# A change to a kernel

A Trainium2 kernel in raw Bass. Each change is traced through the code before it is run; then its result is given, and at the end why.

## The inputs

The reference program's inputs, by name, type and shape:

~~~text
x: float32 [8, 128, 512]
itok_B_0_7: int32 [8]
condB_codebook: float32 [8]
itok_B_2_6: int32 [8]
itok_B_3_7: int32 [8]
L0_cond_W: float32 [512, 512]
L0_cond_Wr: float32 [8, 512]
L0_cond_A: float32 [8, 16, 512]
L0_cond_B: float32 [8, 512, 16]
L1_cond_weight: float32 [512, 512]
L1_cond_scale_log: float32 [512, 4, 1]
L1_cond_lora_A: float32 [64, 512]
L1_cond_lora_B: float32 [512, 64]
L2_cond_W_gate: float32 [1376, 512]
L2_cond_W_up: float32 [1376, 512]
L2_cond_W_down: float32 [512, 1376]
L2_cond_A_gate: float32 [1, 16, 16, 512]
L2_cond_B_gate: float32 [1, 16, 1376, 16]
L2_cond_A_up: float32 [1, 16, 16, 512]
L2_cond_B_up: float32 [1, 16, 1376, 16]
L2_cond_A_down: float32 [1, 16, 16, 1376]
L2_cond_B_down: float32 [1, 16, 512, 16]
L3_cond_A: float32 [8, 512, 16]
L3_cond_B: float32 [8, 16, 512]
~~~

## The kernel

This version passes the check below. Parts that the changes do not touch are left out, as marked.

~~~python
from contextlib import ExitStack
import concourse.bass as bass
from concourse import mybir
ALU = mybir.AluOpType
ACT = mybir.ActivationFunctionType
AX_X = mybir.AxisListType.X
F32 = mybir.dt.float32
F32R = mybir.dt.float32r
I32 = mybir.dt.int32
P = 128
D = 512
KC = D // P
NB = 8
BT = 128
TOK = NB * BT
H = TOK // 2
HB = NB // 2
E = 8
R = 16
R1 = 64
NCB = 8
F = 1376
NJ = -(-F // P)
FP = NJ * P
AW = E * R + E
G4 = 4
PR = 2 * R
UNITS = 2 * NJ
GATE, UP, TDOWN, SPARE, DOWN = 0, 1, 2, 3, 4
def program(nc, t):
    with ExitStack() as ctx:
        cursor = [-(-nc.sbuf_base // 64) * 64]
        def sb(name, shape, dt=F32, at=None):
            n = 4
            for s in shape[1:]:
                n *= s
            off = cursor[0] if at is None else at
            if at is None:
                cursor[0] += -(-n // 64) * 64
            return nc.alloc_sbuf_tensor_at(name, list(shape), dt, offset=off)
        def sem(name):
            return ctx.enter_context(nc.semaphore(name))
        ps = ctx.enter_context(nc.psum_tensor("ps", [P, 8, 512], F32))
        y = sb("y", [P, KC, TOK])
        y_hi = sb("y_hi", [P, KC, TOK], F32R)
        y_lo = sb("y_lo", [P, KC, TOK], F32R)
        aw = sb("aw", [P, KC, AW])
        consts = sb("consts", [P, P + H + 2 * E])
        ident = consts[:, 0:P]
        pair_mask = consts[:, P:P + H]
        e_iota = consts[:, P + H:P + H + E]
        e_rank = consts[:, P + H + E:P + H + 2 * E]
        lang_i = sb("lang_i", [P, NB], I32)
        lang_f = sb("lang_f", [P, NB])
        bias = sb("bias", [P, NB, E])
# ... lines 56 to 59 left out
        gated1 = sb("gated1", [P, HB, E, R])
        gh_hi = sb("gh_hi", [P, TOK], F32R)
        gh_lo = sb("gh_lo", [P, TOK], F32R)
        b0 = sb("b0", [P, D])
        b0_hi = sb("b0_hi", [P, D], F32R)
        b0_lo = sb("b0_lo", [P, D], F32R)
        lb1 = sb("lb1", [R1, D])
        la1 = sb("la1", [R1, D])
        slog = sb("slog", [P, KC * KC])
        scale = sb("scale", [P, KC * KC])
        rscale = sb("rscale", [P, KC * KC])
        cbk = sb("cbk", [P, NCB])
        cbt = sb("cbt", [P, 6, NCB])
        region = cursor[0]
# ... lines 74 to 77 left out
        region2 = cursor[0]
# ... lines 79 to 84 left out
        KB = 1024
        wgu_hi = sb("wgu_hi", [P, 2, 2, KC, P], F32R, at=region)
        wgu_lo = sb("wgu_lo", [P, 2, 2, KC, P], F32R, at=region + 8 * KB)
        wd_hi = sb("wd_hi", [P, 2, D], F32R, at=region + 16 * KB)
        wd_lo = sb("wd_lo", [P, 2, D], F32R, at=region + 20 * KB)
        bl = sb("bl", [P, 2, 2, 2, P], F32R, at=region + 24 * KB)
        ad = sb("ad", [P, 2, 2, 2 * PR], F32R, at=region + 28 * KB)
        act_hi = sb("act_hi", [P, 2, H], F32R, at=region2 + 16 * KB)
        act_lo = sb("act_lo", [P, 2, H], F32R, at=region2 + 20 * KB)
        act = sb("act", [P, 2, H], at=region2 + 24 * KB)
        silu_g = sb("silu_g", [P, 2, H], at=region2 + 28 * KB)
        tg = sb("tg", [P, 2, H], F32R, at=region2)
        tu = sb("tu", [P, 2, H], F32R, at=region2 + 4 * KB)
        td = sb("td", [P, H], F32R, at=region2 + 8 * KB)
        tm = sb("tm", [P, H], at=region2 + 10 * KB)
        t_hi = sb("t_hi", [P, H], F32R, at=region2 + 12 * KB)
        t_lo = sb("t_lo", [P, H], F32R, at=region2 + 14 * KB)
        wgu = sb("wgu", [P, 2, 2, KC, P])
        wd = sb("wd", [P, 2, D])
        blr = sb("blr", [P, 2, 2, 2, P])
        agr = sb("agr", [P, NB, KC, 2, R])
        ag = sb("ag", [P, 4, KC, 2, 2, 2, R], F32R)
        adr = sb("adr", [P, NB, NJ, R])
        bdr = sb("bdr", [P, 2, D])
        bd = sb("bd", [P, 4, D], F32R)
        a3r = sb("a3r", [P, 2, D])
        a3 = sb("a3", [P, 4, D], F32R)
        b3r = sb("b3r", [P, NB, KC, R])
        b3 = sb("b3", [P, 4, KC, 2, 2, R], F32R)
        idx = sb("idx", [1, 2 * NB], I32)
        assert cursor[0] <= nc.sbuf_usable_end
        ld_aw, ld_l1, ld_c, ld_small, ld_w1, ld_w0, ld_b0, ld_idx = (
            sem(n) for n in ("ld_aw", "ld_l1", "ld_c", "ld_small", "ld_w1", "ld_w0", "ld_b0", "ld_idx"))
        ld_x = [sem("ld_x0"), sem("ld_x1")]
        ld_ag, ld_ad, ld_b3 = sem("ld_ag"), sem("ld_ad"), sem("ld_b3")
        ld_bd, ld_a3 = sem("ld_bd"), sem("ld_a3")
        ld_wgu = [sem("ld_wgu0"), sem("ld_wgu1")]
        ld_wd = [sem("ld_wd0"), sem("ld_wd1")]
        ld_bl = [sem("ld_bl0"), sem("ld_bl1")]
        ld_t, ld_td, ld_t3, st_out = sem("ld_t"), sem("ld_td"), sem("ld_t3"), sem("st_out")
        s_delta, s_hlog, s_l0, s_ght, s_w1t, s_l1 = (
            sem(n) for n in ("s_delta", "s_hlog", "s_l0", "s_ght", "s_w1t", "s_l1"))
        s_ta, s_g, s_u, s_d, s_td, s_dn, s_t3, s_o3 = (
            sem(n) for n in ("s_ta", "s_g", "s_u", "s_d", "s_td", "s_dn", "s_t3", "s_o3"))
        a_dc, a_es, a_exp, a_yh, a_w0, a_b0, a_gh, a_w1t = (
            sem(n) for n in ("a_dc", "a_es", "a_exp", "a_yh", "a_w0", "a_b0", "a_gh", "a_w1t"))
        a_th, a_silu, a_ah, a_wg, a_wd, a_bl = (sem(n) for n in ("a_th", "a_silu", "a_ah", "a_wg", "a_wd", "a_bl"))
# ... lines 132 to 134 left out
        v_tm, v_tl, v_act, v_al, v_wg, v_wd, v_ad, v_bl, v_out = (
            sem(n) for n in ("v_tm", "v_tl", "v_act", "v_al", "v_wg", "v_wd", "v_ad", "v_bl", "v_out"))
        p_chain, p_n, p_w, p_ag, p_ad, p_bd, p_a3, p_b3 = (
            sem(n) for n in ("p_chain", "p_n", "p_w", "p_ag", "p_ad", "p_bd", "p_a3", "p_b3"))
        def half(h):
            return slice(h * H, (h + 1) * H)
        def ad_part(s, j, h, part):
            out = ad[:, s, :, part * PR:(part + 1) * PR].rearrange("p a (b r) -> p a b r", b=2)
            raw = adr[:, HB * h:HB * (h + 1), bass.ds(j, 1), :].rearrange("p (a b) j r -> p a b (j r)", b=2)
            return out, raw
        block = ctx.enter_context(nc.Block())
        @block.sync
        def _(sp):
            def chunks(ap):
                return ap.rearrange("(c p) n -> p c n", p=P)
# ... lines 150 to 170 left out
            def adapter2(b):
                return sp.value_load(idx[0:1, b:b + 1], min_val=0, max_val=15)
            def adapter3(b):
                return sp.value_load(idx[0:1, NB + b:NB + b + 1], min_val=0, max_val=7)
            def grouped(tile_ap, b2):
                return [tile_ap[g * PR + b2 * R:g * PR + b2 * R + R] for g in range(G4)]
            def load_a(b):
                i2 = adapter2(b)
                sp.dma_start(agr[:, b], t["agu"][bass.ds(i2, 1)].rearrange("a p n -> (a p) n")).then_inc(ld_ag, 16)
                sp.dma_start(adr[:, b], t["ad"][bass.ds(i2, 1)].rearrange("a p n -> (a p) n")).then_inc(ld_ad, 16)
            def load_b3(b):
                i3 = adapter3(b)
                sp.dma_start(b3r[:, b], t["b3"][bass.ds(i3, 1)].rearrange("a p n -> (a p) n")).then_inc(ld_b3, 16)
            def load_bd_a3(h):
                if h == 1:
                    sp.wait_ge(p_bd, 1)
                    sp.wait_ge(p_a3, 1)
                for b in range(HB):
                    i2 = adapter2(HB * h + b)
                    i3 = adapter3(HB * h + b)
                    for dst in grouped(bdr[:, b // 2], b % 2):
                        sp.dma_start(dst, t["bd"][bass.ds(i2, 1)].rearrange("a r n -> (a r) n")).then_inc(ld_bd, 16)
                    for dst in grouped(a3r[:, b // 2], b % 2):
                        sp.dma_start(dst, t["a3"][bass.ds(i3, 1)].rearrange("a r n -> (a r) n")).then_inc(ld_a3, 16)
            def load_wgu(j, q, s, h):
                if not (isinstance(q, int) and q == 0):
                    sp.wait_ge(a_wg, 2 * q + s - 1)
                    sp.wait_ge(v_wg, 2 * q + s - 1)
                    sp.wait_ge(v_bl, 2 * q + s - 1)
                sp.dma_start(wgu[:, s], t["wgu"][bass.ds(j, 1)].rearrange("j p n -> (j p) n")).then_inc(ld_wgu[s], 16)
                for b in range(HB):
                    for dst in grouped(blr[:, s, b // 2], b % 2):
                        sp.dma_start(dst, t["bgu"][bass.ds(bl_idx[HB * h + b], 1), bass.ds(j, 1)]
                                     .rearrange("a j r n -> (a j r) n")).then_inc(ld_bl[s], 16)
            def load_wd(j, q, s):
                if not (isinstance(q, int) and q == 0):
                    sp.wait_ge(a_wd, 2 * q + s - 1)
                    sp.wait_ge(v_wd, 2 * q + s - 1)
                sp.dma_start(wd[:, s], t["wd"][bass.ds(j, 1)].rearrange("j p n -> (j p) n")).then_inc(ld_wd[s], 16)
# ... lines 210 to 242 left out
        def _(pe):
            def three(out, w_hi, w_lo, r_hi, r_lo, start, stop):
                nc.tensor.matmul(out, w_hi, r_hi, start=start, stop=False, skip_group_check=True)
                nc.tensor.matmul(out, w_hi, r_lo, start=False, stop=False, skip_group_check=True)
                return nc.tensor.matmul(out, w_lo, r_hi, start=False, stop=stop, skip_group_check=True)
            def y_ready(group):
                pe.wait_ge(a_yh, KC * (group + 1))
                pe.wait_ge(v_yl, KC * (group + 1))
# ... lines 251 to 263 left out
            def l0_base(h, o):
                for c in range(KC):
                    three(ps[:, 4 * h + o], w0_hi[:, c, o * P:(o + 1) * P], w0_lo[:, c, o * P:(o + 1) * P],
                          y_hi[:, c, half(h)], y_lo[:, c, half(h)], c == 0, False)
            def l0_lora(h):
                pe.wait_ge(a_b0, 1)
                pe.wait_ge(v_b0, 1)
                pe.wait_ge(a_gh, h + 1)
                pe.wait_ge(v_gh, h + 1)
                for o in range(KC):
                    three(ps[:, 4 * h + o], b0_hi[:, o * P:(o + 1) * P], b0_lo[:, o * P:(o + 1) * P],
                          gh_hi[:, half(h)], gh_lo[:, half(h)], False, True).then_inc(s_l0, 1)
# ... lines 276 to 304 left out
            def l1(h, o):
                for c in range(KC):
                    last = three(ps[:, 4 * h + o], w1t_hi[:, c, o * P:(o + 1) * P], w1t_lo[:, c, o * P:(o + 1) * P],
                                 y_hi[:, c, half(h)], y_lo[:, c, half(h)], c == 0, c == KC - 1)
                last.then_inc(s_l1, 1)
            def t_up(h):
                y_ready(4 + h)
                pe.wait_ge(p_ag, h + 1)
                for p in range(2):
                    out = ps[:, SPARE, p * 2 * BT:(p + 1) * 2 * BT]
                    cols = slice(h * H + p * 2 * BT, h * H + (p + 1) * 2 * BT)
                    for c in range(KC):
                        w = ag[:, 2 * h + p, c].rearrange("p s u b r -> p (s u b r)")
                        nc.tensor.matmul(out, w, y_hi[:, c, cols], start=(c == 0), stop=False, skip_group_check=True)
                        last = nc.tensor.matmul(out, w, y_lo[:, c, cols], start=False, stop=(c == KC - 1), skip_group_check=True)
                last.then_inc(s_ta, 1)
# ... lines 321 to 331 left out
            def gate_or_up(which, bank, s, h, done):
                for c in range(KC):
                    three(ps[:, bank], wgu_hi[:, s, which, c], wgu_lo[:, s, which, c],
                          y_hi[:, c, half(h)], y_lo[:, c, half(h)], c == 0, False)
                tt = tg if which == 0 else tu
                for p in range(2):
                    last = nc.tensor.matmul(ps[:, bank, p * 2 * BT:(p + 1) * 2 * BT], bl[:, s, p, which],
                                            tt[:, h, p * 2 * BT:(p + 1) * 2 * BT], start=False, stop=(p == 1),
                                            skip_group_check=True)
                last.then_inc(done, 1)
            def gate(q, s, h, first=False):
                n = 2 * q + s
                pe.wait_ge(a_wg, n + 1)
                pe.wait_ge(v_wg, n + 1)
                pe.wait_ge(v_bl, n + 1)
                pe.wait_ge(ld_t, 16 * 8 * (h + 1))
                if not first:
                    pe.wait_ge(a_silu, n)
                gate_or_up(0, GATE, s, h, s_g)
            def up(q, s, h, first=False):
                if not first:
                    pe.wait_ge(v_act, 2 * q + s)
                gate_or_up(1, UP, s, h, s_u)
            def t_down(q, s, first):
# ... lines 356 to 359 left out
                pe.wait_ge(v_ad, n + 1)
                for p in range(2):
                    cols = slice(p * 2 * BT, (p + 1) * 2 * BT)
                    out = ps[0:2 * PR, TDOWN, cols]
                    nc.tensor.matmul(out, ad[:, s, p], act_hi[:, s, cols], start=(first and p == 0), stop=False,
                                     skip_group_check=True)
                    last = nc.tensor.matmul(out, ad[:, s, p], act_lo[:, s, cols], start=False, stop=False,
                                            skip_group_check=True)
                return last
            def down(q, s, first=False):
                n = 2 * q + s
                pe.wait_ge(a_wd, n + 1)
                pe.wait_ge(v_wd, n + 1)
                for o in range(KC):
                    last = three(ps[:, DOWN + o], wd_hi[:, s, o * P:(o + 1) * P], wd_lo[:, s, o * P:(o + 1) * P],
                                 act_hi[:, s], act_lo[:, s], first, False)
                last.then_inc(s_d, 1)
            def down_lora(h):
                pe.wait_ge(p_bd, h + 1)
                pe.wait_ge(ld_td, 16 * G4 * (h + 1))
                for o in range(KC):
                    for p in range(2):
                        cols = slice(p * 2 * BT, (p + 1) * 2 * BT)
                        last = nc.tensor.matmul(ps[:, DOWN + o, cols], bd[:, 2 * h + p, o * P:(o + 1) * P], td[:, cols],
                                                start=False, stop=(p == 1), skip_group_check=True)
                    last.then_inc(s_dn, 1)
            def t_three(h):
                y_ready(6 + h)
                pe.wait_ge(p_b3, h + 1)
                for p in range(2):
                    out = ps[0:2 * PR, SPARE, p * 2 * BT:(p + 1) * 2 * BT]
                    cols = slice(h * H + p * 2 * BT, h * H + (p + 1) * 2 * BT)
                    for c in range(KC):
                        w = b3[:, 2 * h + p, c].rearrange("p s b r -> p (s b r)")
                        nc.tensor.matmul(out, w, y_hi[:, c, cols], start=(c == 0), stop=False, skip_group_check=True)
                        last = nc.tensor.matmul(out, w, y_lo[:, c, cols], start=False, stop=(c == KC - 1), skip_group_check=True)
                last.then_inc(s_t3, 1)
            def out_three(h, o, bank):
                if h == 0 and o > 0:
                    pe.wait_ge(v_out, o)
                pe.wait_ge(p_a3, h + 1)
                pe.wait_ge(ld_t3, 16 * G4 * (h + 1))
                for p in range(2):
                    cols = slice(p * 2 * BT, (p + 1) * 2 * BT)
                    last = nc.tensor.matmul(ps[:, bank, cols], a3[:, 2 * h + p, o * P:(o + 1) * P], td[:, cols],
                                            start=(p == 0), stop=True, skip_group_check=True)
                last.then_inc(s_o3, 1)
            for h in range(2):
                n0 = NJ * h
                def at(j):
                    return (n0 + j) // 2, (n0 + j) % 2
# ... lines 411 to 457 left out
        def _(act_e):
            def cast(out, in_):
                return nc.scalar.activation(out, in_, ACT.Copy)
            def split_y(h, c):
                return cast(y_hi[:, c, half(h)], y[:, c, half(h)]).then_inc(a_yh, 1)
            def result_hi(layer, h):
                if layer < 2:
                    act_e.wait_ge((s_l0, s_l1)[layer], KC * (h + 1))
                for c in range(KC):
                    act_e.wait_ge(v_y, KC * (2 * layer + h) + c + 1)
                    split_y(h, c)
# ... lines 469 to 496 left out
            def split_wgu(q, s):
                n = 2 * q + s
                if not (isinstance(q, int) and q == 0):
                    act_e.wait_ge(s_u, n - 1)
                act_e.wait_ge(ld_wgu[s], 16 * (q + 1))
                cast(wgu_hi[:, s].rearrange("p u c f -> p (u c f)"),
                     wgu[:, s].rearrange("p u c f -> p (u c f)")).then_inc(a_wg, 1)
                act_e.wait_ge(ld_bl[s], 16 * HB * G4 * (q + 1))
                cast(bl[:, s].rearrange("p a u f -> p (a u f)"),
                     blr[:, s].rearrange("p a u f -> p (a u f)")).then_inc(a_bl, 1)
            def split_wd(q, s):
                n = 2 * q + s
                if not (isinstance(q, int) and q == 0):
                    act_e.wait_ge(s_d, n - 1)
                act_e.wait_ge(ld_wd[s], 16 * (q + 1))
                cast(wd_hi[:, s], wd[:, s]).then_inc(a_wd, 1)
# ... lines 513 to 516 left out
            def silu(q, s):
                n = 2 * q + s
                act_e.wait_ge(s_g, n + 1)
                if not (isinstance(q, int) and q == 0):
                    act_e.wait_ge(v_act, n - 1)
                nc.scalar.activation(silu_g[:, s], ps[:, GATE], ACT.Silu).then_inc(a_silu, 1)
            def act_split(q, s):
                n = 2 * q + s
                act_e.wait_ge(v_act, n + 1)
                if not (isinstance(q, int) and q == 0):
                    act_e.wait_ge(s_d, n - 1)
                cast(act_hi[:, s], act[:, s]).then_inc(a_ah, 1)
            def ranks_hi(k, rows):
                act_e.wait_ge(v_tm, k)
                cast(t_hi[0:rows], tm[0:rows]).then_inc(a_th, 1)
            def stack(dst, groups, done):
                for g, (src, row) in enumerate(groups):
                    act_e.dma_start(dst[g * PR:(g + 1) * PR].bitcast(F32),
                                    src[row * PR:(row + 1) * PR].bitcast(F32)).then_inc(done, 16)
            def stack_up(h):
                act_e.wait_ge(a_th, h + 1)
                act_e.wait_ge(v_tl, h + 1)
                stack(tg[:, h], ((t_hi, 0), (t_lo, 0), (t_hi, 2), (t_hi, 0)), ld_t)
                stack(tu[:, h], ((t_hi, 1), (t_lo, 1), (t_hi, 3), (t_hi, 1)), ld_t)
            def stack_one(k, done):
                act_e.wait_ge(a_th, k)
                act_e.wait_ge(v_tl, k)
                stack(td, ((t_hi, 0), (t_lo, 0), (t_hi, 1), (t_hi, 0)), done)
            ranks_hi(1, P)
            stack_up(0)
            result_hi(1, 1)
            for h in range(2):
                n0 = NJ * h
                def at(j):
                    return (n0 + j) // 2, (n0 + j) % 2
# ... lines 552 to 554 left out
                split_wd(*at(0))
                act_split(*at(0))
                if h == 0:
                    act_e.wait_ge(ld_t, 128)
                    ranks_hi(2, P)
                    stack_up(1)
                split_wgu(*at(2))
                split_wd(*at(1))
                silu(*at(1))
                if h == 1:
                    ranks_hi(4, 2 * PR)
                    stack_one(4, ld_t3)
                act_split(*at(1))
                split_wgu(*at(3))
                silu(*at(2))
# ... lines 570 to 582 left out
                    act_split(*at(j))
                    if h == 0:
                        split_wgu(*at(j + 2))
                ranks_hi(3 if h == 0 else 5, 2 * PR)
                stack_one(3 if h == 0 else 5, ld_td)
            result_hi(2, 1)
            ranks_hi(6, 2 * PR)
            stack_one(6, ld_t3)
        @block.vector
        def _(dve):
            count = [0]
            def link(ins):
                count[0] += 1
                ins.then_inc(v_chain, 1)
                dve.wait_ge(v_chain, count[0])
            TT, TS = nc.vector.tensor_tensor, nc.vector.tensor_scalar
            def lo_of(out, whole, hi):
                return TT(out, whole, hi.bitcast(F32), ALU.subtract)
            def y_lo_of(group, h, c):
                dve.wait_ge(a_yh, KC * group + c + 1)
                lo_of(y_lo[:, c, half(h)], y[:, c, half(h)], y_hi[:, c, half(h)]).then_inc(v_yl, 1)
# ... lines 604 to 642 left out
                def wide(v):
                    return v.unsqueeze(2).to_broadcast([P, HB, E])
# ... lines 645 to 682 left out
            def quantise(o):
                dve.wait_ge(p_n, o + 1)
                n, q = w1n[:, o], w1q[:, o]
                link(TS(q, n, u[:, 6:7], step[:, 6:7], ALU.is_gt, ALU.mult))
                for k in range(5, -1, -1):
                    link(TS(q, q, step[:, k:k + 1], None, ALU.add))
                    link(nc.vector.scalar_tensor_tensor(q, n, u[:, k:k + 1], q, ALU.is_gt, ALU.mult))
                TS(q, q, c_n[:, 0:1], None, ALU.add).then_inc(v_q, 1)
            def gh_split(h):
                dve.wait_ge(a_gh, h + 1)
                lo_of(gh_lo[:, half(h)], ps[:, 4 + h], gh_hi[:, half(h)]).then_inc(v_gh, 1)
# ... lines 694 to 699 left out
            def add_result(done, h, c, bank):
                dve.wait_ge(done, KC * h + c + 1)
                return TT(y[:, c, half(h)], y[:, c, half(h)], ps[:, bank], ALU.add)
            def results(layer, h, done):
                for c in range(KC):
                    add_result(done, h, c, 4 * h + c).then_inc(v_y, 1)
                for c in range(KC):
                    y_lo_of(2 * (layer + 1) + h, h, c)
# ... lines 708 to 712 left out
            def split_wgu(q, s):
                dve.wait_ge(a_wg, 2 * q + s + 1)
                lo_of(wgu_lo[:, s].rearrange("p u c f -> p (u c f)"), wgu[:, s].rearrange("p u c f -> p (u c f)"),
                      wgu_hi[:, s].rearrange("p u c f -> p (u c f)")).then_inc(v_wg, 1)
                dve.wait_ge(a_bl, 2 * q + s + 1)
                rows = slice(3 * PR, P)
                lo_of(bl[rows, s].rearrange("p a u f -> p (a u f)"), blr[rows, s].rearrange("p a u f -> p (a u f)"),
                      bl[rows, s].rearrange("p a u f -> p (a u f)")).then_inc(v_bl, 1)
            def split_wd(q, s):
                dve.wait_ge(a_wd, 2 * q + s + 1)
                lo_of(wd_lo[:, s], wd[:, s], wd_hi[:, s]).then_inc(v_wd, 1)
            def split_ad(q, s, j, h):
                dve.wait_ge(p_ad, 2 * q + s + 1)
                lo, raw = ad_part(s, j, h, 1)
                TT(lo, raw, ad_part(s, j, h, 0)[0].bitcast(F32), ALU.subtract).then_inc(v_ad, 1)
            def act_up(q, s):
                n = 2 * q + s
                dve.wait_ge(s_u, n + 1)
                dve.wait_ge(a_silu, n + 1)
                if not (isinstance(q, int) and q == 0):
                    dve.wait_ge(a_ah, n - 1)
                    dve.wait_ge(v_al, n - 1)
                TT(act[:, s], silu_g[:, s], ps[:, UP], ALU.mult).then_inc(v_act, 1)
            def act_split(q, s):
                dve.wait_ge(a_ah, 2 * q + s + 1)
                dve.wait_ge(v_act, 2 * q + s + 1)
                lo_of(act_lo[:, s], act[:, s], act_hi[:, s]).then_inc(v_al, 1)
            def ranks(k, done, count_, bank, rows, factor):
                dve.wait_ge(done, count_)
                nc.vector.scalar_tensor_tensor(tm[0:rows], ps[0:rows, bank], factor, pair_mask[0:rows],
                                               ALU.mult, ALU.mult).then_inc(v_tm, 1)
                dve.wait_ge(a_th, k)
                n = rows // 2
                lo_of(t_lo[0:n], tm[0:n], t_hi[0:n]).then_inc(v_tl, 1)
            split_wgu(0, 0)
            split_wgu(0, 1)
            results(1, 0, s_l1)
            add_result(s_l1, 1, 0, 4).then_inc(v_y, 1)
            add_result(s_l1, 1, 1, 5).then_inc(v_y, 1)
            ranks(1, s_ta, 1, SPARE, P, 1.0)
            add_result(s_l1, 1, 2, 6).then_inc(v_y, 1)
            add_result(s_l1, 1, 3, 7).then_inc(v_y, 1)
            for c in range(KC):
                y_lo_of(5, 1, c)
            def out_result(h, c, bank):
                add_result(s_o3, h, c, bank).then_inc(v_out, 1)
            for h in range(2):
                n0 = NJ * h
                def at(j):
                    return (n0 + j) // 2, (n0 + j) % 2
# ... lines 763 to 769 left out
                act_up(*at(0))
                act_split(*at(0))
                if h == 0:
                    dve.wait_ge(ld_t, 128)
                    ranks(2, s_ta, 2, SPARE, P, 1.0)
                split_wgu(*at(2))
                split_wd(*at(1))
                split_ad(*at(1), 1, h)
                if h == 1:
                    dve.wait_ge(ld_td, 16 * G4)
                    ranks(4, s_t3, 1, SPARE, 2 * PR, 2.0)
                act_up(*at(1))
                act_split(*at(1))
                split_wgu(*at(3))
# ... lines 784 to 808 left out
                        split_wgu(*at(j + 2))
                if h == 1:
                    out_result(0, 3, SPARE)
                    dve.wait_ge(ld_t3, 16 * G4)
                else:
                    dve.wait_ge(ld_t, 256)
                ranks(3 if h == 0 else 5, s_td, h + 1, TDOWN, 2 * PR, 1.0)
            for c in range(KC):
                add_result(s_dn, 1, c, DOWN + c).then_inc(v_y, 1)
            for c in range(KC):
                y_lo_of(7, 1, c)
            dve.wait_ge(ld_td, 32 * G4)
            ranks(6, s_t3, 2, SPARE, 2 * PR, 2.0)
            for c in range(KC):
                out_result(1, c, (GATE, UP, TDOWN, SPARE)[c])
        @block.gpsimd
        def _(pool):
            count = [0]
            def link(ins):
                count[0] += 1
                ins.then_inc(p_chain, 1)
                pool.wait_ge(p_chain, count[0])
            TT, copy = nc.gpsimd.tensor_tensor, nc.gpsimd.tensor_copy
            def by_group(v, o):
                return v[:, KC * o:KC * (o + 1)].unsqueeze(2).to_broadcast([P, KC, P])
            def groups(v):
                return v.rearrange("p (g n) -> p g n", g=KC)
# ... lines 836 to 849 left out
            def split(pairs, done):
                for hi, lo, raw in pairs:
                    last = copy(hi, raw)
                link(last)
                for hi, lo, raw in pairs:
                    last = TT(lo, raw, hi.bitcast(F32), ALU.subtract)
                last.then_inc(done, 1)
            def split_ag(h):
                pool.wait_ge(ld_ag, 16 * NB)
                split([(ag[:, b // 2, c, 0, :, b % 2], ag[:, b // 2, c, 1, :, b % 2], agr[:, b, c])
                       for b in range(HB * h, HB * (h + 1)) for c in range(KC)], p_ag)
            def split_b3(h):
                pool.wait_ge(ld_b3, 16 * NB)
                split([(b3[:, b // 2, :, 0, b % 2], b3[:, b // 2, :, 1, b % 2], b3r[:, b])
                       for b in range(HB * h, HB * (h + 1))], p_b3)
            def stack_b(h, dst, raw, ld, done):
                pool.wait_ge(ld, 16 * HB * G4 * (h + 1))
                link(copy(dst[:, 2 * h:2 * h + 2], raw[:]))
                rows = slice(3 * PR, P)
                TT(dst[rows, 2 * h:2 * h + 2], raw[rows], dst[rows, 2 * h:2 * h + 2].bitcast(F32),
                   ALU.subtract).then_inc(done, 1)
                pool.wait_ge(done, h + 1)
            def split_ad(q, s, j, h):
                pool.wait_ge(ld_ad, 16 * NB)
                if not (isinstance(q, int) and q == 0):
                    pool.wait_ge(s_d, 2 * q + s - 1)
                copy(*ad_part(s, j, h, 0)).then_inc(p_ad, 1)
            split_ag(0)
            split_ag(1)
            stack_b(0, bd, bdr, ld_bd, p_bd)
            stack_b(0, a3, a3r, ld_a3, p_a3)
            split_b3(0)
            split_b3(1)
            pool.wait_ge(s_w1t, KC)
            for h in range(2):
                n0 = NJ * h
                def at(j):
                    return (n0 + j) // 2, (n0 + j) % 2
# ... lines 888 to 898 left out
def kernel(**inputs):
# ... lines 900 to 904 left out
    def pad_f(m, axis):
        width = [(0, 0)] * m.ndim
        width[axis] = (0, FP - F)
        return np.pad(m, width)
    def gate_up(wg, wu):
        w = np.stack([pad_f(wg, 0), pad_f(wu, 0)])
        return w.reshape(2, NJ, P, KC, P).transpose(1, 4, 0, 3, 2).reshape(NJ, P, 2 * KC * P)
    consts = np.zeros((P, P + H + 2 * E), np.float32)
    consts[:, 0:P] = np.eye(P)
    consts[:, P:P + H] = 0.5 * ((np.arange(P)[:, None] // R) % 2 == (np.arange(H)[None] // BT) % 2)
    consts[:, P + H:P + H + E] = np.arange(E)
    consts[:, P + H + E:] = E - np.arange(E)
    na = a["L2_cond_A_gate"].shape[1]
    ag = np.stack([a["L2_cond_A_gate"][0], a["L2_cond_A_up"][0]])
    bg = np.stack([pad_f(a["L2_cond_B_gate"][0], 1), pad_f(a["L2_cond_B_up"][0], 1)])
# ... lines 920 to 945 left out
    for name, v in arrays.items():
        v = np.ascontiguousarray(v)
        feeds[name + "_dram"] = v
        aps[name] = nc.dram_tensor(name + "_dram", v.shape, mb.dt.from_np(v.dtype), kind="ExternalInput").ap()
    aps["out"] = nc.dram_tensor("out_dram", (D, TOK), mb.dt.float32, kind="ExternalOutput").ap()
# ... lines 951 to 954 left out
~~~

## The check

Each version is built for the chip and then run in the instruction-level simulator with its race detector on. The run must end, and the outputs must be finite and agree with the reference within bounds. A version can fail by a data race, a semaphore race, a deadlock, NaN or inf, wrong values, a read of memory that it has not written, or a refusal by the build. The simulator fills memory that was never written with NaN and refuses most reads of bytes that still belong to an earlier tile.

## Change 1, to the kernel above

~~~diff
--- before.py
+++ after.py
@@ -24,8 +24,8 @@
 FP = NJ * P
 AW = E * R + E
 G4 = 4
-PR = 2 * R
-UNITS = 2 * NJ
+STACKED = 2 * G4 * R
+UP_PARTS = 16 * 12
 GATE, UP, TDOWN, SPARE, DOWN = 0, 1, 2, 3, 4
 def program(nc, t):
     with ExitStack() as ctx:
@@ -45,11 +45,14 @@
         y_hi = sb("y_hi", [P, KC, TOK], F32R)
         y_lo = sb("y_lo", [P, KC, TOK], F32R)
         aw = sb("aw", [P, KC, AW])
-        consts = sb("consts", [P, P + H + 2 * E])
+        consts = sb("consts", [P, P + 2 * H + 2 * E + 2])
         ident = consts[:, 0:P]
-        pair_mask = consts[:, P:P + H]
-        e_iota = consts[:, P + H:P + H + E]
-        e_rank = consts[:, P + H + E:P + H + 2 * E]
+        up_mask = consts[:, P:P + H]
+        pair_mask = consts[:, P + H:P + 2 * H]
+        e_iota = consts[:, P + 2 * H:P + 2 * H + E]
+        e_rank = consts[:, P + 2 * H + E:P + 2 * H + 2 * E]
+        minus_b_lo = consts[:, P + 2 * H + 2 * E:P + 2 * H + 2 * E + 1]
+        minus_t_lo = consts[:, P + 2 * H + 2 * E + 1:P + 2 * H + 2 * E + 2]
         lang_i = sb("lang_i", [P, NB], I32)
         lang_f = sb("lang_f", [P, NB])
         bias = sb("bias", [P, NB, E])
@@ -60,11 +63,12 @@
         gated1 = sb("gated1", [P, HB, E, R])
         gh_hi = sb("gh_hi", [P, TOK], F32R)
         gh_lo = sb("gh_lo", [P, TOK], F32R)
+        early = cursor[0]
+        lb1 = sb("lb1", [R1, D])
+        la1 = sb("la1", [R1, D])
         b0 = sb("b0", [P, D])
         b0_hi = sb("b0_hi", [P, D], F32R)
         b0_lo = sb("b0_lo", [P, D], F32R)
-        lb1 = sb("lb1", [R1, D])
-        la1 = sb("la1", [R1, D])
         slog = sb("slog", [P, KC * KC])
         scale = sb("scale", [P, KC * KC])
         rscale = sb("rscale", [P, KC * KC])
@@ -88,7 +92,7 @@
         wd_hi = sb("wd_hi", [P, 2, D], F32R, at=region + 16 * KB)
         wd_lo = sb("wd_lo", [P, 2, D], F32R, at=region + 20 * KB)
         bl = sb("bl", [P, 2, 2, 2, P], F32R, at=region + 24 * KB)
-        ad = sb("ad", [P, 2, 2, 2 * PR], F32R, at=region + 28 * KB)
+        ad = sb("ad", [P, 2, HB, G4, R], F32R, at=region + 28 * KB)
         act_hi = sb("act_hi", [P, 2, H], F32R, at=region2 + 16 * KB)
         act_lo = sb("act_lo", [P, 2, H], F32R, at=region2 + 20 * KB)
         act = sb("act", [P, 2, H], at=region2 + 24 * KB)
@@ -110,7 +114,8 @@
         a3r = sb("a3r", [P, 2, D])
         a3 = sb("a3", [P, 4, D], F32R)
         b3r = sb("b3r", [P, NB, KC, R])
-        b3 = sb("b3", [P, 4, KC, 2, 2, R], F32R)
+        b_part = sb("b_part", [P, D])
+        b3 = sb("b3", [P, KC, NB, G4, R], F32R, at=early)
         idx = sb("idx", [1, 2 * NB], I32)
         assert cursor[0] <= nc.sbuf_usable_end
         ld_aw, ld_l1, ld_c, ld_small, ld_w1, ld_w0, ld_b0, ld_idx = (
@@ -121,7 +126,7 @@
         ld_wgu = [sem("ld_wgu0"), sem("ld_wgu1")]
         ld_wd = [sem("ld_wd0"), sem("ld_wd1")]
         ld_bl = [sem("ld_bl0"), sem("ld_bl1")]
-        ld_t, ld_td, ld_t3, st_out = sem("ld_t"), sem("ld_td"), sem("ld_t3"), sem("st_out")
+        ld_t, st_out = sem("ld_t"), sem("st_out")
         s_delta, s_hlog, s_l0, s_ght, s_w1t, s_l1 = (
             sem(n) for n in ("s_delta", "s_hlog", "s_l0", "s_ght", "s_w1t", "s_l1"))
         s_ta, s_g, s_u, s_d, s_td, s_dn, s_t3, s_o3 = (
@@ -138,10 +143,8 @@
             sem(n) for n in ("p_chain", "p_n", "p_w", "p_ag", "p_ad", "p_bd", "p_a3", "p_b3"))
         def half(h):
             return slice(h * H, (h + 1) * H)
-        def ad_part(s, j, h, part):
-            out = ad[:, s, :, part * PR:(part + 1) * PR].rearrange("p a (b r) -> p a b r", b=2)
-            raw = adr[:, HB * h:HB * (h + 1), bass.ds(j, 1), :].rearrange("p (a b) j r -> p a b (j r)", b=2)
-            return out, raw
+        def ad_raw(j, h):
+            return adr[:, HB * h:HB * (h + 1), bass.ds(j, 1), :].rearrange("p b j r -> p b (j r)")
         block = ctx.enter_context(nc.Block())
         @block.sync
         def _(sp):
@@ -173,7 +176,10 @@
             def adapter3(b):
                 return sp.value_load(idx[0:1, NB + b:NB + b + 1], min_val=0, max_val=7)
             def grouped(tile_ap, b2):
-                return [tile_ap[g * PR + b2 * R:g * PR + b2 * R + R] for g in range(G4)]
+                return tile_ap[b2 * G4 * R:(b2 + 1) * G4 * R]
+            def repeated(ap):
+                r, n = ap.shape
+                return ap.unsqueeze(0).to_broadcast([G4, r, n])
             def load_a(b):
                 i2 = adapter2(b)
                 sp.dma_start(agr[:, b], t["agu"][bass.ds(i2, 1)].rearrange("a p n -> (a p) n")).then_inc(ld_ag, 16)
@@ -188,10 +194,10 @@
                 for b in range(HB):
                     i2 = adapter2(HB * h + b)
                     i3 = adapter3(HB * h + b)
-                    for dst in grouped(bdr[:, b // 2], b % 2):
-                        sp.dma_start(dst, t["bd"][bass.ds(i2, 1)].rearrange("a r n -> (a r) n")).then_inc(ld_bd, 16)
-                    for dst in grouped(a3r[:, b // 2], b % 2):
-                        sp.dma_start(dst, t["a3"][bass.ds(i3, 1)].rearrange("a r n -> (a r) n")).then_inc(ld_a3, 16)
+                    sp.dma_start(grouped(bdr[:, b // 2], b % 2),
+                                 repeated(t["bd"][bass.ds(i2, 1)].rearrange("a r n -> (a r) n"))).then_inc(ld_bd, 16)
+                    sp.dma_start(grouped(a3r[:, b // 2], b % 2),
+                                 repeated(t["a3"][bass.ds(i3, 1)].rearrange("a r n -> (a r) n"))).then_inc(ld_a3, 16)
             def load_wgu(j, q, s, h):
                 if not (isinstance(q, int) and q == 0):
                     sp.wait_ge(a_wg, 2 * q + s - 1)
@@ -199,9 +205,9 @@
                     sp.wait_ge(v_bl, 2 * q + s - 1)
                 sp.dma_start(wgu[:, s], t["wgu"][bass.ds(j, 1)].rearrange("j p n -> (j p) n")).then_inc(ld_wgu[s], 16)
                 for b in range(HB):
-                    for dst in grouped(blr[:, s, b // 2], b % 2):
-                        sp.dma_start(dst, t["bgu"][bass.ds(bl_idx[HB * h + b], 1), bass.ds(j, 1)]
-                                     .rearrange("a j r n -> (a j r) n")).then_inc(ld_bl[s], 16)
+                    src = t["bgu"][bass.ds(bl_idx[HB * h + b], 1), bass.ds(j, 1)].rearrange("a j r n -> (a j r) n")
+                    sp.dma_start(grouped(blr[:, s, b // 2].rearrange("p u f -> p (u f)"), b % 2),
+                                 repeated(src)).then_inc(ld_bl[s], 16)
             def load_wd(j, q, s):
                 if not (isinstance(q, int) and q == 0):
                     sp.wait_ge(a_wd, 2 * q + s - 1)
@@ -314,7 +320,7 @@
                     out = ps[:, SPARE, p * 2 * BT:(p + 1) * 2 * BT]
                     cols = slice(h * H + p * 2 * BT, h * H + (p + 1) * 2 * BT)
                     for c in range(KC):
-                        w = ag[:, 2 * h + p, c].rearrange("p s u b r -> p (s u b r)")
+                        w = ag[:, 2 * h + p, c].rearrange("p u b s r -> p (u b s r)")
                         nc.tensor.matmul(out, w, y_hi[:, c, cols], start=(c == 0), stop=False, skip_group_check=True)
                         last = nc.tensor.matmul(out, w, y_lo[:, c, cols], start=False, stop=(c == KC - 1), skip_group_check=True)
                 last.then_inc(s_ta, 1)
@@ -344,7 +350,7 @@
                 pe.wait_ge(a_wg, n + 1)
                 pe.wait_ge(v_wg, n + 1)
                 pe.wait_ge(v_bl, n + 1)
-                pe.wait_ge(ld_t, 16 * 8 * (h + 1))
+                pe.wait_ge(ld_t, UP_PARTS * (h + 1))
                 if not first:
                     pe.wait_ge(a_silu, n)
                 gate_or_up(0, GATE, s, h, s_g)
@@ -360,10 +366,11 @@
                 pe.wait_ge(v_ad, n + 1)
                 for p in range(2):
                     cols = slice(p * 2 * BT, (p + 1) * 2 * BT)
-                    out = ps[0:2 * PR, TDOWN, cols]
-                    nc.tensor.matmul(out, ad[:, s, p], act_hi[:, s, cols], start=(first and p == 0), stop=False,
+                    out = ps[:, TDOWN, cols]
+                    w = ad[:, s, 2 * p:2 * p + 2].rearrange("p b g r -> p (b g r)")
+                    nc.tensor.matmul(out, w, act_hi[:, s, cols], start=(first and p == 0), stop=False,
                                      skip_group_check=True)
-                    last = nc.tensor.matmul(out, ad[:, s, p], act_lo[:, s, cols], start=False, stop=False,
+                    last = nc.tensor.matmul(out, w, act_lo[:, s, cols], start=False, stop=False,
                                             skip_group_check=True)
                 return last
             def down(q, s, first=False):
@@ -376,7 +383,7 @@
                 last.then_inc(s_d, 1)
             def down_lora(h):
                 pe.wait_ge(p_bd, h + 1)
-                pe.wait_ge(ld_td, 16 * G4 * (h + 1))
+                pe.wait_ge(v_tl, 3 + 2 * h)
                 for o in range(KC):
                     for p in range(2):
                         cols = slice(p * 2 * BT, (p + 1) * 2 * BT)
@@ -387,10 +394,10 @@
                 y_ready(6 + h)
                 pe.wait_ge(p_b3, h + 1)
                 for p in range(2):
-                    out = ps[0:2 * PR, SPARE, p * 2 * BT:(p + 1) * 2 * BT]
+                    out = ps[:, SPARE, p * 2 * BT:(p + 1) * 2 * BT]
                     cols = slice(h * H + p * 2 * BT, h * H + (p + 1) * 2 * BT)
                     for c in range(KC):
-                        w = b3[:, 2 * h + p, c].rearrange("p s b r -> p (s b r)")
+                        w = b3[:, c, HB * h + 2 * p:HB * h + 2 * p + 2].rearrange("p b g r -> p (b g r)")
                         nc.tensor.matmul(out, w, y_hi[:, c, cols], start=(c == 0), stop=False, skip_group_check=True)
                         last = nc.tensor.matmul(out, w, y_lo[:, c, cols], start=False, stop=(c == KC - 1), skip_group_check=True)
                 last.then_inc(s_t3, 1)
@@ -398,7 +405,7 @@
                 if h == 0 and o > 0:
                     pe.wait_ge(v_out, o)
                 pe.wait_ge(p_a3, h + 1)
-                pe.wait_ge(ld_t3, 16 * G4 * (h + 1))
+                pe.wait_ge(v_tl, 4 + 2 * h)
                 for p in range(2):
                     cols = slice(p * 2 * BT, (p + 1) * 2 * BT)
                     last = nc.tensor.matmul(ps[:, bank, cols], a3[:, 2 * h + p, o * P:(o + 1) * P], td[:, cols],
@@ -501,7 +508,7 @@
                 act_e.wait_ge(ld_wgu[s], 16 * (q + 1))
                 cast(wgu_hi[:, s].rearrange("p u c f -> p (u c f)"),
                      wgu[:, s].rearrange("p u c f -> p (u c f)")).then_inc(a_wg, 1)
-                act_e.wait_ge(ld_bl[s], 16 * HB * G4 * (q + 1))
+                act_e.wait_ge(ld_bl[s], 16 * HB * (q + 1))
                 cast(bl[:, s].rearrange("p a u f -> p (a u f)"),
                      blr[:, s].rearrange("p a u f -> p (a u f)")).then_inc(a_bl, 1)
             def split_wd(q, s):
@@ -526,23 +533,19 @@
                 if not (isinstance(q, int) and q == 0):
                     act_e.wait_ge(s_d, n - 1)
                 cast(act_hi[:, s], act[:, s]).then_inc(a_ah, 1)
-            def ranks_hi(k, rows):
+            def ranks_hi(k):
                 act_e.wait_ge(v_tm, k)
-                cast(t_hi[0:rows], tm[0:rows]).then_inc(a_th, 1)
-            def stack(dst, groups, done):
-                for g, (src, row) in enumerate(groups):
-                    act_e.dma_start(dst[g * PR:(g + 1) * PR].bitcast(F32),
-                                    src[row * PR:(row + 1) * PR].bitcast(F32)).then_inc(done, 16)
+                cast(t_hi[:], tm[:]).then_inc(a_th, 1)
             def stack_up(h):
                 act_e.wait_ge(a_th, h + 1)
                 act_e.wait_ge(v_tl, h + 1)
-                stack(tg[:, h], ((t_hi, 0), (t_lo, 0), (t_hi, 2), (t_hi, 0)), ld_t)
-                stack(tu[:, h], ((t_hi, 1), (t_lo, 1), (t_hi, 3), (t_hi, 1)), ld_t)
-            def stack_one(k, done):
-                act_e.wait_ge(a_th, k)
-                act_e.wait_ge(v_tl, k)
-                stack(td, ((t_hi, 0), (t_lo, 0), (t_hi, 1), (t_hi, 0)), done)
-            ranks_hi(1, P)
+                for u, dst in enumerate((tg, tu)):
+                    for b in range(2):
+                        to, row = b * G4 * R, (u * 2 + b) * 2 * R
+                        for src, rows, at_ in ((t_hi, 2 * R, 0), (t_hi, R, 2 * R), (t_lo, R, 3 * R)):
+                            act_e.dma_start(dst[to + at_:to + at_ + rows, h].bitcast(F32),
+                                            src[row:row + rows].bitcast(F32)).then_inc(ld_t, 16)
+            ranks_hi(1)
             stack_up(0)
             result_hi(1, 1)
             for h in range(2):
@@ -555,15 +558,14 @@
                 split_wd(*at(0))
                 act_split(*at(0))
                 if h == 0:
-                    act_e.wait_ge(ld_t, 128)
-                    ranks_hi(2, P)
+                    act_e.wait_ge(ld_t, UP_PARTS)
+                    ranks_hi(2)
                     stack_up(1)
                 split_wgu(*at(2))
                 split_wd(*at(1))
                 silu(*at(1))
                 if h == 1:
-                    ranks_hi(4, 2 * PR)
-                    stack_one(4, ld_t3)
+                    ranks_hi(4)
                 act_split(*at(1))
                 split_wgu(*at(3))
                 silu(*at(2))
@@ -583,11 +585,11 @@
                     act_split(*at(j))
                     if h == 0:
                         split_wgu(*at(j + 2))
-                ranks_hi(3 if h == 0 else 5, 2 * PR)
-                stack_one(3 if h == 0 else 5, ld_td)
+                if h == 0:
+                    act_e.wait_ge(ld_t, 2 * UP_PARTS)
+                ranks_hi(3 + 2 * h)
             result_hi(2, 1)
-            ranks_hi(6, 2 * PR)
-            stack_one(6, ld_t3)
+            ranks_hi(6)
         @block.vector
         def _(dve):
             count = [0]
@@ -715,16 +717,16 @@
                 lo_of(wgu_lo[:, s].rearrange("p u c f -> p (u c f)"), wgu[:, s].rearrange("p u c f -> p (u c f)"),
                       wgu_hi[:, s].rearrange("p u c f -> p (u c f)")).then_inc(v_wg, 1)
                 dve.wait_ge(a_bl, 2 * q + s + 1)
-                rows = slice(3 * PR, P)
-                lo_of(bl[rows, s].rearrange("p a u f -> p (a u f)"), blr[rows, s].rearrange("p a u f -> p (a u f)"),
-                      bl[rows, s].rearrange("p a u f -> p (a u f)")).then_inc(v_bl, 1)
+                whole = bl[:, s].rearrange("p a u f -> p (a u f)")
+                nc.vector.scalar_tensor_tensor(whole, whole.bitcast(F32), minus_b_lo,
+                                               blr[:, s].rearrange("p a u f -> p (a u f)"),
+                                               ALU.mult, ALU.add).then_inc(v_bl, 1)
             def split_wd(q, s):
                 dve.wait_ge(a_wd, 2 * q + s + 1)
                 lo_of(wd_lo[:, s], wd[:, s], wd_hi[:, s]).then_inc(v_wd, 1)
             def split_ad(q, s, j, h):
                 dve.wait_ge(p_ad, 2 * q + s + 1)
-                lo, raw = ad_part(s, j, h, 1)
-                TT(lo, raw, ad_part(s, j, h, 0)[0].bitcast(F32), ALU.subtract).then_inc(v_ad, 1)
+                TT(ad[:, s, :, 1], ad_raw(j, h), ad[:, s, :, 0].bitcast(F32), ALU.subtract).then_inc(v_ad, 1)
             def act_up(q, s):
                 n = 2 * q + s
                 dve.wait_ge(s_u, n + 1)
@@ -737,19 +739,23 @@
                 dve.wait_ge(a_ah, 2 * q + s + 1)
                 dve.wait_ge(v_act, 2 * q + s + 1)
                 lo_of(act_lo[:, s], act[:, s], act_hi[:, s]).then_inc(v_al, 1)
-            def ranks(k, done, count_, bank, rows, factor):
+            def ranks_up(h):
+                dve.wait_ge(s_ta, h + 1)
+                TT(tm[:], ps[:, SPARE], up_mask, ALU.mult).then_inc(v_tm, 1)
+                dve.wait_ge(a_th, h + 1)
+                lo_of(t_lo[:], tm[:], t_hi[:]).then_inc(v_tl, 1)
+            def ranks_stacked(k, done, count_, bank, factor):
                 dve.wait_ge(done, count_)
-                nc.vector.scalar_tensor_tensor(tm[0:rows], ps[0:rows, bank], factor, pair_mask[0:rows],
-                                               ALU.mult, ALU.mult).then_inc(v_tm, 1)
+                nc.vector.scalar_tensor_tensor(tm[:], ps[:, bank], factor, pair_mask, ALU.mult, ALU.mult).then_inc(v_tm, 1)
                 dve.wait_ge(a_th, k)
-                n = rows // 2
-                lo_of(t_lo[0:n], tm[0:n], t_hi[0:n]).then_inc(v_tl, 1)
+                nc.vector.scalar_tensor_tensor(td[:], t_hi[:].bitcast(F32), minus_t_lo, tm[:],
+                                               ALU.mult, ALU.add).then_inc(v_tl, 1)
             split_wgu(0, 0)
             split_wgu(0, 1)
             results(1, 0, s_l1)
             add_result(s_l1, 1, 0, 4).then_inc(v_y, 1)
             add_result(s_l1, 1, 1, 5).then_inc(v_y, 1)
-            ranks(1, s_ta, 1, SPARE, P, 1.0)
+            ranks_up(0)
             add_result(s_l1, 1, 2, 6).then_inc(v_y, 1)
             add_result(s_l1, 1, 3, 7).then_inc(v_y, 1)
             for c in range(KC):
@@ -770,14 +776,13 @@
                 act_up(*at(0))
                 act_split(*at(0))
                 if h == 0:
-                    dve.wait_ge(ld_t, 128)
-                    ranks(2, s_ta, 2, SPARE, P, 1.0)
+                    dve.wait_ge(ld_t, UP_PARTS)
+                    ranks_up(1)
                 split_wgu(*at(2))
                 split_wd(*at(1))
                 split_ad(*at(1), 1, h)
                 if h == 1:
-                    dve.wait_ge(ld_td, 16 * G4)
-                    ranks(4, s_t3, 1, SPARE, 2 * PR, 2.0)
+                    ranks_stacked(4, s_t3, 1, SPARE, 2.0)
                 act_up(*at(1))
                 act_split(*at(1))
                 split_wgu(*at(3))
@@ -809,16 +814,12 @@
                         split_wgu(*at(j + 2))
                 if h == 1:
                     out_result(0, 3, SPARE)
-                    dve.wait_ge(ld_t3, 16 * G4)
-                else:
-                    dve.wait_ge(ld_t, 256)
-                ranks(3 if h == 0 else 5, s_td, h + 1, TDOWN, 2 * PR, 1.0)
+                ranks_stacked(3 + 2 * h, s_td, h + 1, TDOWN, 1.0)
             for c in range(KC):
                 add_result(s_dn, 1, c, DOWN + c).then_inc(v_y, 1)
             for c in range(KC):
                 y_lo_of(7, 1, c)
-            dve.wait_ge(ld_td, 32 * G4)
-            ranks(6, s_t3, 2, SPARE, 2 * PR, 2.0)
+            ranks_stacked(6, s_t3, 2, SPARE, 2.0)
             for c in range(KC):
                 out_result(1, c, (GATE, UP, TDOWN, SPARE)[c])
         @block.gpsimd
@@ -856,28 +857,40 @@
                 last.then_inc(done, 1)
             def split_ag(h):
                 pool.wait_ge(ld_ag, 16 * NB)
-                split([(ag[:, b // 2, c, 0, :, b % 2], ag[:, b // 2, c, 1, :, b % 2], agr[:, b, c])
+                split([(ag[:, b // 2, c, :, b % 2, 0], ag[:, b // 2, c, :, b % 2, 1], agr[:, b, c])
                        for b in range(HB * h, HB * (h + 1)) for c in range(KC)], p_ag)
             def split_b3(h):
-                pool.wait_ge(ld_b3, 16 * NB)
-                split([(b3[:, b // 2, :, 0, b % 2], b3[:, b // 2, :, 1, b % 2], b3r[:, b])
-                       for b in range(HB * h, HB * (h + 1))], p_b3)
+                for b in range(HB * h, HB * (h + 1)):
+                    raw = b3r[:, b]
+                    for g in (2, 3):
+                        copy(b3[:, :, b, g], raw)
+                    link(copy(b3[:, :, b, 0], raw))
+                    last = TT(b3[:, :, b, 1], raw, b3[:, :, b, 0].bitcast(F32), ALU.subtract)
+                last.then_inc(p_b3, 1)
             def stack_b(h, dst, raw, ld, done):
-                pool.wait_ge(ld, 16 * HB * G4 * (h + 1))
-                link(copy(dst[:, 2 * h:2 * h + 2], raw[:]))
-                rows = slice(3 * PR, P)
-                TT(dst[rows, 2 * h:2 * h + 2], raw[rows], dst[rows, 2 * h:2 * h + 2].bitcast(F32),
-                   ALU.subtract).then_inc(done, 1)
+                pool.wait_ge(ld, 16 * HB * (h + 1))
+                out = dst[:, 2 * h:2 * h + 2]
+                link(copy(out, raw[:]))
+                for p in range(2):
+                    link(nc.gpsimd.tensor_scalar(b_part[:], out[:, p].bitcast(F32), minus_b_lo, None, ALU.mult))
+                    last = TT(out[:, p], raw[:, p], b_part[:], ALU.add)
+                    if p == 0:
+                        link(last)
+                last.then_inc(done, 1)
                 pool.wait_ge(done, h + 1)
             def split_ad(q, s, j, h):
                 pool.wait_ge(ld_ad, 16 * NB)
                 if not (isinstance(q, int) and q == 0):
                     pool.wait_ge(s_d, 2 * q + s - 1)
-                copy(*ad_part(s, j, h, 0)).then_inc(p_ad, 1)
+                copy(ad[:, s, :, 0], ad_raw(j, h))
+                copy(ad[:, s, :, 2], ad_raw(j, h))
+                copy(ad[:, s, :, 3], ad_raw(j, h)).then_inc(p_ad, 1)
             split_ag(0)
             split_ag(1)
             stack_b(0, bd, bdr, ld_bd, p_bd)
             stack_b(0, a3, a3r, ld_a3, p_a3)
+            pool.wait_ge(ld_b3, 16 * NB)
+            pool.wait_ge(s_l0, 2 * KC)
             split_b3(0)
             split_b3(1)
             pool.wait_ge(s_w1t, KC)
@@ -909,11 +922,11 @@
     def gate_up(wg, wu):
         w = np.stack([pad_f(wg, 0), pad_f(wu, 0)])
         return w.reshape(2, NJ, P, KC, P).transpose(1, 4, 0, 3, 2).reshape(NJ, P, 2 * KC * P)
-    consts = np.zeros((P, P + H + 2 * E), np.float32)
-    consts[:, 0:P] = np.eye(P)
-    consts[:, P:P + H] = 0.5 * ((np.arange(P)[:, None] // R) % 2 == (np.arange(H)[None] // BT) % 2)
-    consts[:, P + H:P + H + E] = np.arange(E)
-    consts[:, P + H + E:] = E - np.arange(E)
+    row, col = np.arange(P)[:, None], np.arange(H)[None]
+    consts = np.concatenate([
+        np.eye(P), 0.5 * (row // (2 * R) % 2 == col // BT % 2), 0.5 * (row // (G4 * R) == col // BT % 2),
+        np.arange(E) + 0 * row, E - np.arange(E) + 0 * row, -1.0 * (row // R % G4 == 2),
+        -1.0 * (row // R % G4 == 3)], axis=1).astype(np.float32)
     na = a["L2_cond_A_gate"].shape[1]
     ag = np.stack([a["L2_cond_A_gate"][0], a["L2_cond_A_up"][0]])
     bg = np.stack([pad_f(a["L2_cond_B_gate"][0], 1), pad_f(a["L2_cond_B_up"][0], 1)])
~~~

### Trace

1. Hunks in diff order.
- Constants: `PR` and `UNITS` go; `STACKED` and `UP_PARTS = 192` come.
- `consts` widens from 656 to 1170 columns, with two masks and two [P,1] columns.
- `lb1` and `la1` move before `b0`, and `early` marks their start.
- `ad` becomes [P,2,4,4,16]. `b_part` is new. `b3` becomes [P,4,8,4,16] at `early`.
- Semaphores `ld_td` and `ld_t3` go; `ad_part` becomes `ad_raw`.
- SP: one broadcast DMA replaces four in the bd, a3 and bgu loads.
- PE: weight views of `ag`, `ad`, `b3`; 128-row outputs in TDOWN and SPARE; waits on `ld_t` and `v_tl`.
- ACT: `ld_bl` count, `ranks_hi`, 12 DMAs per `stack_up`, no `stack_one`.
- DVE: `split_wgu`, `split_ad`, `ranks_up`, `ranks_stacked` writing `td`.
- Pool: `split_ag`, `split_b3`, `stack_b`, `split_ad`, and a wait on `s_l0`.
- Host: `consts` is rebuilt.

2. Host columns: 128 + 512 + 512 + 8 + 8 + 1 + 1 = 1170. The device has P + 2H + 2E + 2 = 128 + 1024 + 16 + 2 = 1170. The order is eye, up mask, pair mask, iota, rank, b_lo, t_lo, as the slices name them.

3. Space. `consts` grows from 2624 to 4680 bytes, padded to 4736: +2112. `b_part` adds 2048. The old `b3` of 4·4·2·2·16·4 = 4096 leaves the cursor. Net growth is 64 bytes; the full total cannot be formed. `ad` doubles to 2048 bytes at region+28K, ending at +30K. The lines that size the region are left out. Its first write still follows `pool.wait_ge(s_w1t, KC)`.

4. Does `b3` overwrite live data at `early`? It takes 4·8·4·16·4 = 8192 bytes, over `lb1`, `la1`, `b0` and `b0_hi` (2048 each); `b0_lo` is untouched. Pool waits `s_l0, 2 * KC` = 8. `l0_lora` increments `s_l0` four times per half, each on the last matmul of a `three`, so 8 means both halves have read `b0_hi`. `b0` is read to make `b0_hi` and `b0_lo`, and PE waited `a_b0` and `v_b0` first. `la1` and `lb1` feed the early delta; their reads are left out. The name `s_delta` and the Pool normalisation before this point suggest that they come earlier.

5. Could this new Pool wait close a cycle? Printed `l0_lora` needs `a_b0`, `v_b0`, `a_gh` and `v_gh`, nothing from `p_b3`. `p_ag` and the first increments of `p_bd` and `p_a3` come before the wait in Pool order. `t_three` alone needs `p_b3`, much later. No cycle shows.

6. Broadcast DMAs: destination [64, n], source [4,16,n]. The element order is g, r, n on both sides, so partition b2·64 + g·16 + r receives row r. Are unequal ranks accepted? `wgu[:, s]` is [P,2,KC,P] against a 2-D source, so the builder already takes them. The Trainium skill permits a source to repeat, and the SBUF side keeps its partitions in dim 0. Counts: 4 DMAs × 16 = 64 per load, and `16 * HB * (q + 1)` gives 64 at q=0 and 128 at q=1. `stack_b` waits 64, then 128.

7. Do the groups add up? A-side up rows are `(u b s r)`. For u=0, b=1, row = 32, the 32 rows being A_hi then A_lo. `stack_up` puts 32 rows of `t_hi` at 64, 16 rows of `t_hi` at 96, and 16 of `t_lo` at 112. Groups 0..3 of T are hi(A_hi), hi(A_lo), hi(A_hi), lo(A_hi). B has raw minus hi where `row // R % G4 == 2`, elsewhere 0·hi + raw written as F32R. The products are B_hi·hi, B_hi·A_lo part, B_lo·hi, B_hi·lo: the old four.
`up_mask` uses row//32 % 2 = b, with the old factor 0.5.

8. Down side: `ad` groups are hi, lo, hi, hi: Pool writes 0, 2 and 3, DVE writes 1. `td` is `t_hi * minus_t_lo + tm`: group 3 is tm − t_hi, the others round tm. `pair_mask` is row//64 against col//128 % 2, matching `(b g r)`. The same four products result. `b3` has 0, 2, 3 raw and 1 lo, and factor 2.0·0.5 = 1.

9. PSUM. `t_down` has start only at first and p=0. Now all four quadrants are written, so the whole bank is cleared, and p=1 overwrites clear bits. In `t_three` the second half's start clears bits only after the first half is finished; data stays.

10. Counts of `ld_t`: 2·2·3 = 12 DMAs, 192 per call. PE waits 192 and 384. ACT waits 192 before `ranks_hi(2)` and DVE before `ranks_up(1)`. The second stack is issued only after ACT has passed 192, so no mixed increments meet that wait. The removed DVE wait for 256 guarded `t_lo`, which k=3 no longer writes. ACT's `2 * UP_PARTS` = 384 before `ranks_hi(3)` guards `t_hi`.

11. `td`, `tm` and `t_hi` reuse, with the old stacking waits gone. `v_tl` is 1, 2 (up), 3, 4, 5, 6; PE waits 3 and 5 in `down_lora`, 4 and 6 in `out_three`.
- k=4 over k=3: DVE waits `s_t3` 1, and `t_three(0)` needs `y_ready(6)`, hence the results of `down_lora(0)`.
- k=5 over k=4: `out_result(0, 3, SPARE)` waits `s_o3` 4, so all `out_three(0)` reads are over.
- k=6 over k=5: `add_result(s_dn, 1, 3, ...)` waits 8.
ACT rewrites `t_hi` only after `v_tm` k, which DVE raises after those waits; each implies the previous `v_tl`. These close.

12. Pool chains. In `stack_b`, the copy, `tensor_scalar` and first TT are linked, so `b_part` is neither read early nor overwritten early; the second TT raises `done`. In `split_b3`, groups 2 and 3 carry no increment. By the Trainium skill's GPSIMD page each core takes its share of instructions in turn and completion needs all eight, so the last TT covers them; its one read of Pool-written data, group 0, is linked. `split_ad` likewise raises `p_ad` on its third copy, and DVE raises `v_ad` before PE reads. All operands are SBUF; the [P,1] scalar is fp32.

13. Who orders `minus_b_lo` for Pool? `consts` lands under `ld_c`, and no printed Pool line waits on it. Pool's opening lines and part of DVE's and PE's are left out, so whether an earlier chain already implies `ld_c` cannot be settled. Before `stack_b`, Pool has worked on the scaled W1, which depends on other engines, and DVE uses `e_iota` and PE `ident` early. This stays open as the likeliest data race.

14. DVE `split_wgu` in place: input and output of `bl` share the same bytes and pattern, ordered after `a_bl`. SP reloads `blr` only after `v_bl`. `ag` slices [P,2,16] match `agr[:, b, c]`.

15. Weighing: values, counts and reuse orders all close in printed lines. Two items lean on left-out lines: the `consts` read on Pool and the `la1`/`lb1` overlay. The riskiest new access of the closed ones is `b3` over `b0_hi`, closed by `pool.wait_ge(s_l0, 2 * KC)`. The forecast is a pass, with a data race as the main alternative.

Verdict before the run: it passes the check (chance of passing: 77 in 100).

### Result

The version passed the check.

## Why change 1 passed

A near version failed with a data race:

~~~text
RaceCondition: Single-core race (core 0)
WRITE(tu_94) without proper synchronization with prior op READ(b_part_110) which is Pool instruction #103, but this WRITE is only synchronized with Pool instructions through #61. The current op is SDMA packets on HWDGE queue of Activation (qActDynamicHW) engines 0,1,2,3,4,5,6,7,8,9,10,11,12,13,14,15 (#6 on engine 0).
Prior Instruction I-3397 :  PL TensorTensor wait:S[p_chain]>=26 out=[dt.float32r@a3_108_set+512:[[2048, 128], [1, 512]]] in=[dt.float32@a3r_107_set+512:[[1024, 128], [1, 512]], dt.float32@b_part_110_set:[[512, 128], [1, 512]]] op=AluOpType.add  update:S[p_a3]++1
[cut]
~~~

From that version to this one:

~~~diff
--- before.py
+++ after.py
@@ -115,5 +115,5 @@
         a3 = sb("a3", [P, 4, D], F32R)
         b3r = sb("b3r", [P, NB, KC, R])
-        b_part = sb("b_part", [P, D], at=region2 + 4 * KB)
+        b_part = sb("b_part", [P, D])
         b3 = sb("b3", [P, KC, NB, G4, R], F32R, at=early)
         idx = sb("idx", [1, 2 * NB], I32)
~~~

The easiest place to break is the new Pool scratch `b_part`. The line `b_part = sb("b_part", [P, D])` gives it 2048 bytes of its own per partition.

The near version used `at=region2 + 4 * KB`, the start of `tu`, so `b_part` covered `tu[:, 0]`. The message names the pair: Activation's DMA writes `tu` while Pool `#103` reads `b_part` and raises `p_a3`.

`stack_up(0)` waits only on `a_th` and `v_tl`. Behind these stand `ranks_up(0)`, `s_ta` and PE's `t_up(0)`, which waits `p_ag` 1. `split_ag(0)` and `split_ag(1)` hold 32 Pool instructions each, and each `stack_b` holds 5. Counting back from `#103`, the last of `stack_b(0, a3, ...)`, gives 103 - 10 - 32 = 61. That is the end of `split_ag(0)` and the message's "through #61". Nothing on that path waits `p_a3`.

The rule comes from the message and the code: a DMA may not overwrite bytes whose last Pool read it does not wait for. With separate storage no such wait is needed. The other overlay, `b3` at `early`, does have its wait, `pool.wait_ge(s_l0, 2 * KC)`, after the last `b0_hi` reads. How the near version behaves on a chip: not run.

The trace in hindsight. The forecast was right. Step 12 decided the order inside `b_part`: the linked copy, `tensor_scalar` and first TT. Step 3 placed it on the cursor (2112 + 2048 - 4096 = 64 bytes), but no step compared its address with `tu` or followed `stack_up(0)` back to `p_ag` 1, which falls short of the last `b_part` read and so left the near version unordered. Step 4 closed the `b0_hi` overlay with the count of 8.

Steps 4 and 13 rested on left-out lines: the `la1` and `lb1` reads and Pool's order after `ld_c`. Step 13's "Pool has worked on the scaled W1" was a guess. The pass settles both doubts for the simulator. Step 11 leaned on the partly unprinted results after `down_lora(0)`. The space total stayed open, and the build accepted it.

To carry over. When a change adds a scratch tile for one engine, check its address range against every tile placed with `at=`, and follow the waits of each later writer of those bytes, DMAs included, back to the scratch's last read.
